# A change to a kernel

A Trainium2 kernel in Tile for eight cores. Each change is traced through the code before it is run; then its result is given, and at the end why.

## The inputs

From the reference program:

~~~python
kernel_name = 'mk_xattn_ffn_d1_seqx_r2_380688'
~~~

The reference program's inputs, by name, type and shape, before any split over the cores:

~~~text
x: bfloat16 [8, 512, 1024]
ctx_512: bfloat16 [8, 512, 256]
L0_ffn_select_weight: bfloat16 [8, 1024, 8]
L0_ffn_select_mean_diff: bfloat16 [8, 1024]
L0_ffn_imp_center: bfloat16 [8]
L0_ffn_imp_slope: bfloat16 [8]
L0_ffn_lora_update: bfloat16 [8, 1024, 8]
L0_ffn_lora_degen: bfloat16 [8, 1024, 8]
L0_ffn_bias_w: bfloat16 [8, 1024]
L0_ffn_debias_w: bfloat16 [8, 1024]
~~~

## The kernel

This version passes the check below.

~~~python
from contextlib import ExitStack
import concourse.bass as bass
from concourse import mybir
from concourse.kernels.custom_comms.operand import get_peer_info
from concourse.libnrt import ArmIdentity
BF = mybir.dt.bfloat16
F32 = mybir.dt.float32
ALU = mybir.AluOpType
ACTF = mybir.ActivationFunctionType
AX = mybir.AxisListType
ET = mybir.EngineType
E = 1024
EPS = 1e-5
SCALE = 1.0 / (32.0 ** 0.5)
CHUNKS = [(0, 1), (128, 1), (256, 1), (384, 1)]
def input_shard_spec():
    s = (("core_a", "core_b", "hbm"), None, None)
    return {"x": s, "ctx_512": s}
def chip(arm):
    base = int(arm) - int(arm) % 8
    by_rank = {a.logical % 8: a.pa for a in (ArmIdentity(base + j, n=512) for j in range(8))}
    return [by_rank[r] for r in range(8)]
def kernel(tc, ins, outs):
    nc = tc.nc
    x, ctx = ins["x"], ins["ctx_512"]
    out = outs[0]
    st = ExitStack()
    const = st.enter_context(tc.sbuf_pool(name="const", bufs=1))
    work = st.enter_context(tc.sbuf_pool(name="work", bufs=3))
    ptp = st.enter_context(tc.sbuf_pool(name="ptp", bufs=8))
    ps_s = st.enter_context(tc.psum_pool(name="ps_s", bufs=3))
    ps_o = st.enter_context(tc.psum_pool(name="ps_o", bufs=1))
    ps_m = st.enter_context(tc.psum_pool(name="ps_m", bufs=1))
    x_sb = [const.tile([128, E], BF, name=f"x_sb{i}") for i in range(4)]
    c_sb = const.tile([128, 4, 256], BF, name="c_sb")
    nc.sync.dma_start(out=x_sb[0][:, 0:512], in_=x[0, 0:128, 0:512])
    nc.scalar.dma_start(out=x_sb[0][:, 512:1024], in_=x[0, 0:128, 512:1024])
    nc.sync.dma_start(out=c_sb[:], in_=ctx[0].rearrange("(p c) e -> p c e", p=128))
    for qc in range(1, 4):
        nc.sync.dma_start(out=x_sb[qc][:], in_=x[0, qc * 128:(qc + 1) * 128, :])
    w_raw = const.tile([128, 8, 4, 16], BF, name="w_raw")
    u_raw = const.tile([128, 8, 4, 16], BF, name="u_raw")
    g_raw = const.tile([128, 8, 4, 16], BF, name="g_raw")
    mdb = const.tile([24, E], BF, name="mdb")
    dgT = const.tile([72, E], BF, name="dgT")
    nc.sync.dma_start(out=mdb[0:8, :], in_=ins["L0_ffn_select_mean_diff"][:, :])
    nc.sync.dma_start(out=mdb[8:16, :], in_=ins["L0_ffn_debias_w"][:, :])
    nc.sync.dma_start(out=mdb[16:24, :], in_=ins["L0_ffn_bias_w"][:, :])
    for t_, nm in ((w_raw, "L0_ffn_select_weight"), (u_raw, "L0_ffn_lora_update"), (g_raw, "L0_ffn_lora_degen")):
        nc.sync.dma_start(out=t_[:].rearrange("p n j r -> p (n j) r"),
                          in_=ins[nm].ap().rearrange("n (j p b) s -> p (n j) (b s)", j=4, b=2))
    cen_b = const.tile([128, 8], BF, name="cen_b")
    slp_b = const.tile([128, 8], BF, name="slp_b")
    nc.sync.dma_start(out=cen_b[:], in_=ins["L0_ffn_imp_center"].ap().rearrange("(o n) -> o n", o=1).broadcast_to([128, 8]))
    nc.sync.dma_start(out=slp_b[:], in_=ins["L0_ffn_imp_slope"].ap().rearrange("(o n) -> o n", o=1).broadcast_to([128, 8]))
    xres = []
    for ci, (t0, s) in enumerate(CHUNKS):
        if s == 1:
            xres.append(x_sb[ci])
            continue
        n, fs = 128 // s, E // s
        xr = const.tile([128, fs], BF, name=f"xr{ci}")
        for i in range(s):
            nc.sync.dma_start(out=xr[i * n:(i + 1) * n, :], in_=x[0, t0:t0 + n, i * fs:(i + 1) * fs])
        xres.append(xr)
    ident = const.tile([128, 128], BF, name="ident")
    nc.gpsimd.memset(ident[:], 1.0)
    nc.gpsimd.affine_select(out=ident[:], in_=ident[:], compare_op=ALU.is_equal, fill=0.0, base=0,
                            pattern=[[-1, 128]], channel_multiplier=1)
    mhalf = const.tile([128, 1], F32, name="mhalf")
    nc.gpsimd.memset(mhalf[:], -0.5)
    zed = const.tile([128, 256], BF, name="zed")
    nc.vector.memset(zed[:], 0.0)
    kT = const.tile([128, 2, 4, 128], BF, name="kT")
    v_sb = const.tile([128, 4, 8, 33], BF, name="v_sb")
    nc.gpsimd.memset(v_sb[:], 1.0)
    qT = [const.tile([128, 8, 128], BF, name=f"qT{i}") for i in range(4)]
    def rstd(ve):
        rs = work.tile([128, 1], F32, tag="rs", name="rs")
        nc.gpsimd.tensor_tensor(out=rs[:], in0=ve[:], in1=mhalf[:], op=ALU.pow)
        return rs
    def prep_q(c):
        stt = work.tile([128, 2, 6], F32, tag="bst", name="bst")
        for hf in range(2):
            nc.vector.bn_stats(out=stt[:, hf, :], in_=x_sb[c][:, hf * 512:(hf + 1) * 512])
            if c and not hf:
                yield
        mv = work.tile([128, 2], F32, tag="mv", name="mv")
        nc.vector.bn_aggr(out=mv[:], in_=stt[:])
        ve = work.tile([128, 1], F32, tag="ve", name="ve")
        nc.vector.tensor_scalar_add(ve[:], mv[:, 1:2], EPS)
        rs = rstd(ve)
        yield
        q = [None, None]
        def norm(half):
            q[half] = work.tile([128, 4, 4, 32], BF, tag=f"q{half}", name="q")
            nc.vector.tensor_scalar(
                out=q[half][:].rearrange("p g v d -> p v g d"),
                in0=x_sb[c][:, half * 512:(half + 1) * 512].rearrange("p (v g d) -> p v g d", v=4, g=4),
                scalar1=mv[:, 0:1], scalar2=rs[:, 0:1], op0=ALU.subtract, op1=ALU.mult)
        def trans(half):
            pq = ps_m.tile([128, 4, 128], BF, tag="m", name="pq")
            for g in range(4):
                nc.tensor.transpose(pq[:, g, :], q[half][:, g].rearrange("p v d -> p (v d)"), ident[:])
            nc.vector.tensor_copy(qT[c][:, half * 4:half * 4 + 4, :], pq[:])
        if c == 0:
            norm(0)
            trans(0)
            norm(1)
            yield
            trans(1)
            yield
            return
        yield
        norm(0)
        norm(1)
        yield
        yield
        trans(0)
        yield
        trans(1)
        yield
    pk = [ps_s.tile([128, 4, 128], BF, tag="s", name=f"pk{i}") for i in range(2)]
    pw = ps_s.tile([128, 256], F32, tag="s", name="pw")
    def warm(k):
        for _ in range(k):
            nc.tensor.matmul(pw[:], lhsT=zed[:, 0:128], rhs=zed[:], start=True, stop=True)
    def prep_k(half):
        for t in range(4):
            nc.tensor.transpose(pk[half][:, t, :], c_sb[:, t, half * 128:(half + 1) * 128], ident[:])
    def copy_k(half, copy):
        copy(kT[:, half], pk[half][:])
    wall = const.tile([128, 8, 8, 17], BF, name="wall")
    crow = const.tile([2, 136], BF, name="crow")
    ones2 = const.tile([2, 128], BF, name="ones2")
    nc.vector.memset(ones2[:], 1.0)
    cen_s = const.tile([128, 8], F32, name="cen_s")
    blk = {}
    def prep_ffn():
        nc.gpsimd.tensor_copy(wall[:, :, :, 0:8].rearrange("p k n s -> p n k s"),
                              w_raw[:].rearrange("p n j (b s) -> p n (j b) s", b=2))
        yield
        pm = ps_m.tile([128, 8, 24], BF, tag="m", name="pm")
        mv_ = mdb[:].rearrange("n (j p b) -> n j b p", j=4, b=2)
        for kb in range(8):
            nc.tensor.transpose(pm[:, kb, :], mv_[:, kb // 2, kb % 2, :], ident[0:24, 0:24])
        mdT = const.tile([128, 8, 24], BF, name="mdT")
        nc.vector.tensor_copy(mdT[:], pm[:])
        yield
        nc.gpsimd.tensor_scalar(out=wall[:, :, :, 8], in0=mdT[:, :, 0:8], scalar1=-2.0, scalar2=None, op0=ALU.mult)
        nc.gpsimd.tensor_copy(wall[:, :, :, 9:17].rearrange("p k n s -> p n k s"),
                              u_raw[:].rearrange("p n j (b s) -> p n (j b) s", b=2))
        msk = const.tile([16, 8, 17], F32, name="msk")
        nc.gpsimd.memset(msk[:], -1.0)
        nc.gpsimd.memset(msk[:, :, 8:9], -0.5)
        yield
        nc.gpsimd.affine_select(out=msk[:, :, 0:9], in_=msk[:, :, 0:9], compare_op=ALU.is_equal, fill=0.0, base=0,
                                pattern=[[-1, 8], [0, 9]], channel_multiplier=1)
        nc.gpsimd.affine_select(out=msk[:, :, 9:17], in_=msk[:, :, 9:17], compare_op=ALU.is_equal, fill=0.0, base=-8,
                                pattern=[[-1, 8], [0, 8]], channel_multiplier=1)
        ones16 = const.tile([16, 2], F32, name="ones16")
        nc.gpsimd.memset(ones16[:], 1.0)
        yield
        gal = const.tile([128, 8, 8, 9], BF, name="gal")
        nc.gpsimd.tensor_copy(gal[:, :, :, 0:8].rearrange("p k n h -> p n k h"),
                              g_raw[:].rearrange("p n j (b h) -> p n (j b) h", b=2))
        nc.gpsimd.tensor_copy(gal[:, :, :, 8], mdT[:, :, 16:24])
        yield
        yield
        pc = ps_m.tile([16, 8, 17], F32, tag="m", name="pc")
        for kb in range(8):
            nc.tensor.matmul(pc[:].rearrange("p n s -> p (n s)"), lhsT=mdT[:, kb, 0:16],
                             rhs=wall[:, kb].rearrange("p n s -> p (n s)"), start=(kb == 0), stop=(kb == 7))
        cm = const.tile([16, 8, 17], F32, name="cm")
        nc.vector.tensor_tensor(out=cm[:], in0=pc[:], in1=msk[:], op=ALU.mult)
        yield
        yield
        pb = ps_m.tile([2, 136], F32, tag="m", name="pb")
        nc.tensor.matmul(pb[:], lhsT=ones16[:], rhs=cm[:].rearrange("p n s -> p (n s)"), start=True, stop=True)
        chi = const.tile([2, 136], BF, name="chi")
        nc.vector.tensor_copy(chi[:], pb[:])
        nc.vector.scalar_tensor_tensor(out=crow[:], in0=chi[:], scalar=selrow[:, 0:1], in1=pb[:],
                                       op0=ALU.mult, op1=ALU.add)
        yield
        for hf in range(2):
            pd = ps_m.tile([72, 4, 128], BF, tag="m", name="pd")
            for kk in range(4):
                nc.tensor.transpose(pd[:, kk, :], gal[:, hf * 4 + kk].rearrange("p n h -> p (n h)"), ident[:])
            nc.vector.tensor_copy(dgT[:, hf * 512:hf * 512 + 512].rearrange("h (j p b) -> h j b p", j=2, b=2),
                                  pd[:].rearrange("h (j b) p -> h j b p", b=2))
            yield
        nc.gpsimd.tensor_tensor(out=cen_s[:], in0=cen_b[:], in1=slp_b[:], op=ALU.mult)
        for s in sorted({s_ for _, s_ in CHUNKS if s_ > 1}):
            n = 128 // s
            b = const.tile([128, 128], F32, name=f"blk{s}")
            nc.gpsimd.memset(b[:], 0.0)
            for dl in range(-(s - 1), s):
                nc.gpsimd.affine_select(out=b[:], in_=b[:], compare_op=ALU.not_equal, fill=1.0 / s, base=dl * n,
                                        pattern=[[-1, 128]], channel_multiplier=1)
                yield
            blk[s] = b
        yield
    prio = const.tile([128, 8], F32, name="prio")
    nc.gpsimd.iota(prio[:], pattern=[[-1, 8]], base=8, channel_multiplier=0, allow_small_or_imprecise_dtypes=True)
    selrow = const.tile([2, 1], F32, name="selrow")
    nc.gpsimd.iota(selrow[:], pattern=[[0, 1]], base=0, channel_multiplier=-1, allow_small_or_imprecise_dtypes=True)
    NCH = len(CHUNKS)
    za = [const.tile([128, 8, 9], F32, name=f"za{ci}") for ci in range(NCH)]
    for ci in range(NCH):
        nc.vector.memset(za[ci][:, :, 8:9], 1.0)
    x2 = [const.tile([128, E // s], F32, name=f"x2_{ci}") for ci, (t0, s) in enumerate(CHUNKS)]
    gat = [const.tile([128, 8, E // s], BF, name=f"gat{ci}") for ci, (t0, s) in enumerate(CHUNKS)]
    bst2 = [const.tile([128, 2 // s, 6], F32, name=f"bst2_{ci}") for ci, (t0, s) in enumerate(CHUNKS)]
    class Round:
        def __init__(self, ci, half, gp, left):
            self.ci, self.half, self.gp, self.left, self.po = ci, half, gp, left, None
    def groups():
        for ci, (t0, s) in enumerate(CHUNKS):
            if s == 1:
                for half in range(2):
                    for gp in range(2):
                        r = Round(ci, half, gp, 2)
                        for gi in range(2):
                            yield ci, r, half, gp * 2 + gi, 1
            else:
                for gp in range(2):
                    r = Round(ci, 0, gp, 2)
                    for half in range(2):
                        yield ci, r, half, gp * 2, 2
    def qk_exp(u):
        ci, r, half, g0, ng = u
        t0, s = CHUNKS[ci]
        n = 128 // s
        qc, off = t0 // 128, t0 % 128
        sc = [ps_s.tile([128, 2, 4, ng, n], F32, tag="s", name="sc") for _ in range(2)]
        for t in range(4):
            for kvl in range(4):
                b = kvl * 32
                nc.tensor.matmul(sc[kvl // 2][:, kvl % 2, t], lhsT=kT[b:b + 32, half, t, :],
                                 rhs=qT[qc][b:b + 32, half * 4 + g0:half * 4 + g0 + ng, off:off + n],
                                 start=True, stop=True, tile_position=(b, 0))
        pts = []
        for i in range(2):
            pt = ptp.tile([128, 2, 4, ng, n], BF, tag="pt", name="pt")
            nc.scalar.activation(out=pt[:].rearrange("p a b c d -> p (a b c d)"),
                                 in_=sc[i][:].rearrange("p a b c d -> p (a b c d)"), func=ACTF.Exp, scale=SCALE)
            pts.append(pt)
        return pts
    def pv(u, pts):
        ci, r, half, g0, ng = u
        t0, s = CHUNKS[ci]
        n = 128 // s
        if r.po is None:
            r.po = ps_o.tile([128, 8, 33], F32, tag="o", name="po")
        part = half if s == 2 else 0
        for kvl in range(4):
            for gi in range(ng):
                slot = kvl * 2 + (g0 + gi) % 2
                for t in range(4):
                    nc.tensor.matmul(r.po[part * n:part * n + n, slot, :], lhsT=pts[kvl // 2][:, kvl % 2, t, gi, :],
                                     rhs=v_sb[:, t, half * 4 + kvl, :], start=(t == 0), stop=(t == 3),
                                     tile_position=(0, part * n))
        r.left -= 1
        if r.left:
            return None
        rc = work.tile([128, 8], F32, tag="rc", name="rc")
        nc.vector.reciprocal(rc[:], r.po[:, :, 32])
        on = work.tile([128, 8, 32], F32, tag="on", name="on")
        nc.vector.tensor_tensor(out=on[:], in0=r.po[:, :, 0:32],
                                in1=rc[:].unsqueeze(2).broadcast_to([128, 8, 32]), op=ALU.mult)
        def fv(ap):
            hb = r.half * 512
            return ap[:, hb:hb + 512].rearrange("p (k g d) -> p k g d", k=4, g=2)[:, :, r.gp, :]
        eng = nc.vector if ci == len(CHUNKS) - 1 else nc.gpsimd
        eng.tensor_tensor(out=fv(x2[ci]), in0=fv(xres[ci]), in1=on[:].rearrange("p (k g) d -> p k (g d)", g=2),
                          op=ALU.add)
        if r.gp == 0:
            return None
        def stats():
            nc.vector.bn_stats(out=bst2[ci][:, r.half, :], in_=x2[ci][:, r.half * 512:r.half * 512 + 512])
        return stats
    tail = [False]
    lock = [None]
    def pst(shape, dt, name):
        if tail[0]:
            return ps_s.tile(shape, dt, tag="s", name=name)
        return ps_m.tile(shape, dt, tag="m", name=name)
    def ffn(ci, cc):
        t0, s = CHUNKS[ci]
        n, fs, nb = 128 // s, E // s, 8 // s
        mv = work.tile([128, 2], F32, tag="mv2", name="mv2")
        nc.vector.bn_aggr(out=mv[:], in_=bst2[ci][:])
        ve = work.tile([128, 1], F32, tag="ve2", name="ve2")
        if s == 1:
            mean = mv[:, 0:1]
            nc.vector.tensor_scalar_add(ve[:], mv[:, 1:2], EPS)
        else:
            nc.vector.scalar_tensor_tensor(out=mv[:, 1:2], in0=mv[:, 0:1], scalar=mv[:, 0:1], in1=mv[:, 1:2],
                                           op0=ALU.mult, op1=ALU.add)
            yield
            pmv = pst([128, 2], F32, "pmv")
            nc.tensor.matmul(pmv[:], lhsT=blk[s][:], rhs=mv[:], start=True, stop=True)
            mvc = work.tile([128, 2], F32, tag="mvc", name="mvc")
            nc.vector.tensor_copy(mvc[:], pmv[:])
            mean = mvc[:, 0:1]
            nc.vector.scalar_tensor_tensor(out=ve[:], in0=mvc[:, 0:1], scalar=mvc[:, 0:1], in1=mvc[:, 1:2],
                                           op0=ALU.mult, op1=ALU.subtract)
            nc.vector.tensor_scalar(out=ve[:], in0=ve[:], scalar1=-1.0, scalar2=EPS, op0=ALU.mult, op1=ALU.add)
        rs = rstd(ve)
        hh = work.tile([128, 1], F32, tag="hh", name="hh")
        nc.vector.reciprocal(hh[:], ve[:])
        nc.vector.tensor_scalar(out=hh[:], in0=hh[:], scalar1=-E * EPS, scalar2=float(E), op0=ALU.mult, op1=ALU.add)
        yield
        yield
        h = work.tile([128, fs], BF, tag="h", name="h")
        nc.vector.tensor_scalar(out=h[:], in0=x2[ci][:], scalar1=mean, scalar2=rs[:, 0:1],
                                op0=ALU.subtract, op1=ALU.mult)
        yield
        yield
        hv = h[:].rearrange("t (j p b) -> t j b p", p=128, b=2)
        hT = work.tile([128, nb, 128], BF, tag="hT", name="hT")
        for l0 in range(0, nb, 4):
            ph = pst([128, 4, 128], BF, "ph")
            for lb in range(l0, l0 + 4):
                nc.tensor.transpose(ph[:, lb - l0, :], hv[:, lb // 2, lb % 2, :], ident[:])
            nc.vector.tensor_copy(hT[:, l0:l0 + 4], ph[:])
            yield
        pr = pst([128, 8, 17], F32, "pr")
        lock[0] = ci
        for i in range(s):
            nc.tensor.matmul(pr[i * n:i * n + n].rearrange("p n s -> p (n s)"), lhsT=ones2[:, 0:n], rhs=crow[:],
                             start=True, stop=False, tile_position=(0, i * n))
        for kb in range(8):
            src, lb = kb // nb, kb % nb
            for i in range(s):
                nc.tensor.matmul(pr[i * n:i * n + n].rearrange("p n s -> p (n s)"),
                                 lhsT=hT[:, lb, src * n:src * n + n],
                                 rhs=wall[:, kb].rearrange("p n s -> p (n s)"), start=False, stop=(kb == 7),
                                 tile_position=(0, i * n))
            if kb == 3 and not tail[0]:
                yield
        df = work.tile([128, 8, 8], F32, tag="df", name="df")
        nc.vector.tensor_copy(df[:], pr[:, :, 0:8])
        den = work.tile([128, 8], F32, tag="den", name="den")
        nc.vector.tensor_scalar_add(den[:], pr[:, :, 8], hh[:, 0:1])
        nc.vector.tensor_copy(za[ci][:, :, 0:8], pr[:, :, 9:17])
        lock[0] = None
        yield
        nc.vector.tensor_tensor(out=df[:], in0=df[:], in1=df[:], op=ALU.mult)
        nc.vector.reciprocal(den[:], den[:])
        num = work.tile([128, 8], F32, tag="num", name="num")
        nc.vector.tensor_reduce(out=num[:], in_=df[:], axis=AX.X, op=ALU.add)
        nc.vector.tensor_tensor(out=den[:], in0=den[:], in1=slp_b[:], op=ALU.mult)
        nc.vector.tensor_tensor(out=num[:], in0=num[:], in1=den[:], op=ALU.mult)
        nc.vector.tensor_tensor(out=num[:], in0=num[:], in1=cen_s[:], op=ALU.subtract)
        yield
        yield
        ez = work.tile([128, 8], F32, tag="ez", name="ez")
        nc.scalar.activation(out=ez[:], in_=num[:], func=ACTF.Exp, scale=-1.0)
        yield
        yield
        dd = work.tile([128, 8], F32, tag="dd", name="dd")
        nc.vector.tensor_scalar_add(dd[:], ez[:], 1.0)
        dm = work.tile([128, 1], F32, tag="dm", name="dm")
        nc.vector.tensor_reduce(out=dm[:], in_=dd[:], axis=AX.X, op=ALU.min)
        oh = work.tile([128, 8], F32, tag="oh", name="oh")
        nc.vector.scalar_tensor_tensor(out=oh[:], in0=dd[:], scalar=dm[:, 0:1], in1=prio[:],
                                       op0=ALU.is_equal, op1=ALU.mult)
        gm = work.tile([128, 1], F32, tag="gm", name="gm")
        nc.vector.reciprocal(gm[:], dm[:])
        cm = work.tile([128, 1], F32, tag="cm", name="cm")
        nc.vector.tensor_reduce(out=cm[:], in_=oh[:], axis=AX.X, op=ALU.max)
        om = work.tile([128, 1], F32, tag="om", name="om")
        nc.gpsimd.tensor_scalar(out=om[:], in0=gm[:], scalar1=-1.0, scalar2=1.0, op0=ALU.mult, op1=ALU.add)
        dg = work.tile([128, 128], BF, tag="dg", name="dg")
        nc.gpsimd.tensor_scalar(out=dg[:], in0=ident[:], scalar1=om[:, 0:1], scalar2=None, op0=ALU.mult)
        nc.vector.tensor_scalar(out=oh[:], in0=oh[:], scalar1=cm[:, 0:1], scalar2=gm[:, 0:1],
                                op0=ALU.is_equal, op1=ALU.mult)
        z = work.tile([128, 72], BF, tag="z", name="z")
        nc.vector.tensor_tensor(out=z[:].rearrange("p (n s) -> p n s", s=9), in0=za[ci][:],
                                in1=oh[:].unsqueeze(2).broadcast_to([128, 8, 9]), op=ALU.mult)
        yield
        yield
        pz = pst([72, n], BF, "pz")
        nc.tensor.transpose(pz[:], z[0:n, :], ident[0:n, 0:n])
        zT = work.tile([72, n], BF, tag="zT", name="zT")
        nc.vector.tensor_copy(zT[:], pz[:])
        yield
        y = gat[ci]
        for c0 in range(0, fs, 512):
            w = min(512, fs)
            pf = pst([128, w], F32, "pf")
            for i in range(s):
                nc.tensor.matmul(pf[i * n:i * n + n, :], lhsT=zT[:], rhs=dgT[:, i * fs + c0:i * fs + c0 + w],
                                 start=True, stop=False, tile_position=(0, i * n))
            nc.tensor.matmul(pf[:], lhsT=dg[:], rhs=h[:, c0:c0 + w], start=False, stop=True)
            nc.vector.tensor_tensor(out=y[:, 0, c0:c0 + w], in0=pf[:], in1=x2[ci][:, c0:c0 + w], op=ALU.add)
            yield
        for arm in tc.SwitchCoreId([ET.Pool], n=256):
            rank = arm.logical % 8
            pas = chip(arm)
            if rank == 0:
                cc.wait_entry_barrier(synchronizes=[y[:, 1:8, :]])
                cc.wait_inc(cc.sems[ci], sum(get_peer_info(pas[r], pas[0]).peer_dma_mask.bit_count()
                                             for r in range(1, 8)), acquire=[y[:, 1:8, :]])
            else:
                p = get_peer_info(arm.pa, pas[0])
                cc.remote_dma(y[:, rank, :], y[:, 0, :], remote_sem=cc.sems[ci], pid=p.peer_pid,
                              routing_id=p.peer_routing_id, dma_engine_mask=p.peer_dma_mask)
        for arm in tc.SwitchCoreId([ET.SP], n=256):
            if arm.logical % 8 == 0:
                for i in range(s):
                    nc.sync.dma_start(out=out[:, t0:t0 + n, i * fs:(i + 1) * fs].rearrange("r t f -> t r f"),
                                      in_=y[i * n:i * n + n, :, :])
        yield
    with tc.collective(replica_groups=[list(range(8))], shared_outs=[g[:, 1:8, :] for g in gat], sems=NCH) as cc:
        lanes = {"w": [], "q": []}
        def step(key):
            if lock[0] is not None and lock[0] != key:
                return
            while lanes.get(key):
                try:
                    next(lanes[key][0])
                    return
                except StopIteration:
                    lanes[key].pop(0)
            lanes.pop(key, None)
        man = tc.manual_schedule(engines={ET.PE, ET.Activation, ET.DVE, ET.Pool})
        man.__enter__()
        pq0 = prep_q(0)
        next(pq0)
        warm(9)
        prep_k(0)
        copy_k(0, nc.scalar.copy)
        nc.gpsimd.tensor_copy(v_sb[:, :, :, 0:32], c_sb[:].rearrange("p c (k d) -> p c k d", d=32))
        prep_k(1)
        copy_k(1, nc.scalar.copy)
        next(pq0)
        lanes["w"] += [prep_ffn()]
        lanes["q"] += [pq0, prep_q(1)]
        us = list(groups())
        D = 2
        pts = []
        last = {}
        for k, u in enumerate(us):
            last[u[0]] = k
        todo = []
        for k in range(len(us) + D):
            if k < len(us):
                pts.append(qk_exp(us[k]))
            else:
                tail[0] = True
            if k in (9, 17):
                lanes["q"] = [prep_q(2 if k == 9 else 3)]
            f = pv(us[k - D], pts[k - D]) if k >= D else None
            for rr in range(2):
                for key in list(lanes):
                    if key != "q" or rr == 0:
                        step(key)
                if rr == 0:
                    for g_ in todo:
                        g_()
                    todo = [f] if f else []
            if k >= D:
                ci = us[k - D][0]
                if last[ci] == k - D:
                    for g_ in todo:
                        g_()
                    todo = []
                    lanes[ci] = [ffn(ci, cc)]
            if k == len(us) - 1:
                man.__exit__(None, None, None)
        while lanes:
            for key in list(lanes):
                step(key)
    st.close()
~~~

## The check

Each version is built for the chip and then run in the instruction-level simulator with its race detector on. The run must end, and the outputs must be finite and agree with the reference within bounds. A version can fail by a data race, a semaphore race, a deadlock, NaN or inf, wrong values, a read of memory that it has not written, or a refusal by the build. The simulator fills memory that was never written with NaN and refuses most reads of bytes that still belong to an earlier tile. Tile gives a tile its slot at its first write; tiles of one tag take their slots in the order in which the code first writes them, while other ready work may be reordered; a deadlock over slots is found when the kernel is built.

## Change 1, to the kernel above

~~~diff
--- before.py
+++ after.py
@@ -12,6 +12,7 @@
 E = 1024
 EPS = 1e-5
 SCALE = 1.0 / (32.0 ** 0.5)
+KMAX2 = (75.0 / (32.0 * SCALE)) ** 2
 CHUNKS = [(0, 1), (128, 1), (256, 1), (384, 1)]
 def input_shard_spec():
     s = (("core_a", "core_b", "hbm"), None, None)
@@ -27,6 +28,7 @@
     st = ExitStack()
     const = st.enter_context(tc.sbuf_pool(name="const", bufs=1))
     work = st.enter_context(tc.sbuf_pool(name="work", bufs=3))
+    fx = st.enter_context(tc.sbuf_pool(name="fx", bufs=2))
     ptp = st.enter_context(tc.sbuf_pool(name="ptp", bufs=8))
     ps_s = st.enter_context(tc.psum_pool(name="ps_s", bufs=3))
     ps_o = st.enter_context(tc.psum_pool(name="ps_o", bufs=1))
@@ -34,8 +36,8 @@
     x_sb = [const.tile([128, E], BF, name=f"x_sb{i}") for i in range(4)]
     c_sb = const.tile([128, 4, 256], BF, name="c_sb")
     nc.sync.dma_start(out=x_sb[0][:, 0:512], in_=x[0, 0:128, 0:512])
-    nc.scalar.dma_start(out=x_sb[0][:, 512:1024], in_=x[0, 0:128, 512:1024])
-    nc.sync.dma_start(out=c_sb[:], in_=ctx[0].rearrange("(p c) e -> p c e", p=128))
+    nc.scalar.dma_start(out=c_sb[:], in_=ctx[0].rearrange("(p c) e -> p c e", p=128))
+    nc.sync.dma_start(out=x_sb[0][:, 512:1024], in_=x[0, 0:128, 512:1024])
     for qc in range(1, 4):
         nc.sync.dma_start(out=x_sb[qc][:], in_=x[0, qc * 128:(qc + 1) * 128, :])
     w_raw = const.tile([128, 8, 4, 16], BF, name="w_raw")
@@ -130,6 +132,77 @@
             nc.tensor.transpose(pk[half][:, t, :], c_sb[:, t, half * 128:(half + 1) * 128], ident[:])
     def copy_k(half, copy):
         copy(kT[:, half], pk[half][:])
+    blk4 = const.tile([128, 4], BF, name="blk4")
+    nc.gpsimd.memset(blk4[:], 1.0)
+    nc.gpsimd.affine_select(out=blk4[:], in_=blk4[:], compare_op=ALU.is_ge, fill=0.0, base=0,
+                            pattern=[[-32, 4]], channel_multiplier=1)
+    nc.gpsimd.affine_select(out=blk4[:], in_=blk4[:], compare_op=ALU.is_ge, fill=0.0, base=31,
+                            pattern=[[32, 4]], channel_multiplier=-1)
+    ksq = [const.tile([128, 4, 128], BF, name=f"ksq{i}") for i in range(2)]
+    unsafe = const.tile([1, 1], mybir.dt.int32, name="unsafe")
+    def k_norms():
+        nrm = ps_s.tile([128, 2, 4, 4], F32, tag="s", name="nrm")
+        for half in range(2):
+            for t in range(4):
+                nc.tensor.matmul(nrm[:, half, t, :], lhsT=ksq[half][:, t, :], rhs=blk4[:], start=True, stop=True)
+        m1 = work.tile([128, 1], BF, tag="m1", name="m1")
+        nc.vector.tensor_reduce(out=m1[:], in_=nrm[:].rearrange("p a b c -> p (a b c)"), axis=AX.X, op=ALU.max)
+        pm1 = ps_s.tile([1, 128], BF, tag="s", name="pm1")
+        nc.tensor.transpose(pm1[:], m1[:], ident[:])
+        m2 = work.tile([1, 1], F32, tag="m2", name="m2")
+        nc.vector.tensor_reduce(out=m2[:], in_=pm1[:], axis=AX.X, op=ALU.max)
+        nc.vector.tensor_scalar(out=unsafe[:], in0=m2[:], scalar1=KMAX2, scalar2=None, op0=ALU.is_gt)
+    def exact_attention():
+        for c in range(4):
+            stt = fx.tile([128, 2, 6], F32, tag="bst", name="bst")
+            for hf in range(2):
+                nc.vector.bn_stats(out=stt[:, hf, :], in_=x_sb[c][:, hf * 512:(hf + 1) * 512])
+            mv = fx.tile([128, 2], F32, tag="mv", name="mv")
+            nc.vector.bn_aggr(out=mv[:], in_=stt[:])
+            ve = fx.tile([128, 1], F32, tag="ve", name="ve")
+            nc.vector.tensor_scalar_add(ve[:], mv[:, 1:2], EPS)
+            rs = fx.tile([128, 1], F32, tag="rs", name="rs")
+            nc.gpsimd.tensor_tensor(out=rs[:], in0=ve[:], in1=mhalf[:], op=ALU.pow)
+            for half in range(2):
+                q = fx.tile([128, 4, 4, 32], BF, tag=f"q{half}", name="q")
+                nc.vector.tensor_scalar(
+                    out=q[:].rearrange("p g v d -> p v g d"),
+                    in0=x_sb[c][:, half * 512:(half + 1) * 512].rearrange("p (v g d) -> p v g d", v=4, g=4),
+                    scalar1=mv[:, 0:1], scalar2=rs[:, 0:1], op0=ALU.subtract, op1=ALU.mult)
+                pq = ps_m.tile([128, 4, 128], BF, tag="m", name="pq")
+                for g in range(4):
+                    nc.tensor.transpose(pq[:, g, :], q[:, g].rearrange("p v d -> p (v d)"), ident[:])
+                qx = fx.tile([128, 4, 128], BF, tag="qx", name="qx")
+                nc.vector.tensor_copy(qx[:], pq[:])
+                for g in range(4):
+                    for kvl in range(4):
+                        b, kv = kvl * 32, half * 4 + kvl
+                        sx = ps_s.tile([128, 512], F32, tag="s", name="sx")
+                        nc.tensor.matmul(sx[:], lhsT=qx[b:b + 32, g, :],
+                                         rhs=kT[b:b + 32, half].rearrange("p c k -> p (c k)"),
+                                         start=True, stop=True, tile_position=(b, 0))
+                        nm = fx.tile([128, 1], F32, tag="nm", name="nm")
+                        nc.vector.tensor_reduce(out=nm[:], in_=sx[:], axis=AX.X, op=ALU.max)
+                        nc.vector.tensor_scalar(out=nm[:], in0=nm[:], scalar1=-SCALE, scalar2=None, op0=ALU.mult)
+                        px = fx.tile([128, 4, 128], BF, tag="px", name="px")
+                        nc.scalar.activation(out=px[:].rearrange("p c k -> p (c k)"), in_=sx[:], func=ACTF.Exp,
+                                             scale=SCALE, bias=nm[:, 0:1])
+                        pp = ps_m.tile([128, 4, 128], BF, tag="m", name="pp")
+                        for t in range(4):
+                            nc.tensor.transpose(pp[:, t, :], px[:, t, :], ident[:])
+                        pxT = fx.tile([128, 4, 128], BF, tag="pxT", name="pxT")
+                        nc.vector.tensor_copy(pxT[:], pp[:])
+                        ox = ps_o.tile([128, 33], F32, tag="o", name="ox")
+                        for t in range(4):
+                            nc.tensor.matmul(ox[:], lhsT=pxT[:, t, :], rhs=v_sb[:, t, kv, :],
+                                             start=(t == 0), stop=(t == 3))
+                        rx = fx.tile([128, 1], F32, tag="rx", name="rx")
+                        nc.vector.reciprocal(rx[:], ox[:, 32:33])
+                        xc = x_sb[c][:, kv * 128 + g * 32:kv * 128 + g * 32 + 32]
+                        nc.vector.scalar_tensor_tensor(out=xc, in0=ox[:, 0:32], scalar=rx[:, 0:1], in1=xc,
+                                                       op0=ALU.mult, op1=ALU.add)
+        nc.vector.memset(kT[:], 0.0)
+        nc.vector.memset(v_sb[:, :, :, 0:32], 0.0)
     wall = const.tile([128, 8, 8, 17], BF, name="wall")
     crow = const.tile([2, 136], BF, name="crow")
     ones2 = const.tile([2, 128], BF, name="ones2")
@@ -209,7 +282,8 @@
     for ci in range(NCH):
         nc.vector.memset(za[ci][:, :, 8:9], 1.0)
     x2 = [const.tile([128, E // s], F32, name=f"x2_{ci}") for ci, (t0, s) in enumerate(CHUNKS)]
-    gat = [const.tile([128, 8, E // s], BF, name=f"gat{ci}") for ci, (t0, s) in enumerate(CHUNKS)]
+    PIECES = [[(0, E)]] * (NCH - 1) + [[(c0, 256) for c0 in range(0, E, 256)]]
+    gat = [[const.tile([128, 8, w], BF, name=f"gat{ci}_{c0}") for c0, w in PIECES[ci]] for ci in range(NCH)]
     bst2 = [const.tile([128, 2 // s, 6], F32, name=f"bst2_{ci}") for ci, (t0, s) in enumerate(CHUNKS)]
     class Round:
         def __init__(self, ci, half, gp, left):
@@ -386,34 +460,34 @@
         zT = work.tile([72, n], BF, tag="zT", name="zT")
         nc.vector.tensor_copy(zT[:], pz[:])
         yield
-        y = gat[ci]
-        for c0 in range(0, fs, 512):
-            w = min(512, fs)
-            pf = pst([128, w], F32, "pf")
-            for i in range(s):
-                nc.tensor.matmul(pf[i * n:i * n + n, :], lhsT=zT[:], rhs=dgT[:, i * fs + c0:i * fs + c0 + w],
-                                 start=True, stop=False, tile_position=(0, i * n))
-            nc.tensor.matmul(pf[:], lhsT=dg[:], rhs=h[:, c0:c0 + w], start=False, stop=True)
-            nc.vector.tensor_tensor(out=y[:, 0, c0:c0 + w], in0=pf[:], in1=x2[ci][:, c0:c0 + w], op=ALU.add)
-            yield
-        for arm in tc.SwitchCoreId([ET.Pool], n=256):
-            rank = arm.logical % 8
-            pas = chip(arm)
-            if rank == 0:
-                cc.wait_entry_barrier(synchronizes=[y[:, 1:8, :]])
-                cc.wait_inc(cc.sems[ci], sum(get_peer_info(pas[r], pas[0]).peer_dma_mask.bit_count()
-                                             for r in range(1, 8)), acquire=[y[:, 1:8, :]])
-            else:
-                p = get_peer_info(arm.pa, pas[0])
-                cc.remote_dma(y[:, rank, :], y[:, 0, :], remote_sem=cc.sems[ci], pid=p.peer_pid,
-                              routing_id=p.peer_routing_id, dma_engine_mask=p.peer_dma_mask)
-        for arm in tc.SwitchCoreId([ET.SP], n=256):
-            if arm.logical % 8 == 0:
-                for i in range(s):
-                    nc.sync.dma_start(out=out[:, t0:t0 + n, i * fs:(i + 1) * fs].rearrange("r t f -> t r f"),
-                                      in_=y[i * n:i * n + n, :, :])
-        yield
-    with tc.collective(replica_groups=[list(range(8))], shared_outs=[g[:, 1:8, :] for g in gat], sems=NCH) as cc:
+        for pi, (c0, w) in enumerate(PIECES[ci]):
+            y = gat[ci][pi]
+            for c1 in range(0, w, 512):
+                w1 = min(w, 512)
+                pf = pst([128, w1], F32, "pf")
+                nc.tensor.matmul(pf[:], lhsT=zT[:], rhs=dgT[:, c0 + c1:c0 + c1 + w1], start=True, stop=False)
+                nc.tensor.matmul(pf[:], lhsT=dg[:], rhs=h[:, c0 + c1:c0 + c1 + w1], start=False, stop=True)
+                nc.vector.tensor_tensor(out=y[:, 0, c1:c1 + w1], in0=pf[:], in1=x2[ci][:, c0 + c1:c0 + c1 + w1],
+                                        op=ALU.add)
+                yield
+            sem = cc.sems[ci + pi]
+            for arm in tc.SwitchCoreId([ET.Pool], n=256):
+                rank = arm.logical % 8
+                pas = chip(arm)
+                if rank == 0:
+                    cc.wait_entry_barrier(synchronizes=[y[:, 1:8, :]])
+                    cc.wait_inc(sem, sum(get_peer_info(pas[r], pas[0]).peer_dma_mask.bit_count()
+                                         for r in range(1, 8)), acquire=[y[:, 1:8, :]])
+                else:
+                    p = get_peer_info(arm.pa, pas[0])
+                    cc.remote_dma(y[:, rank, :], y[:, 0, :], remote_sem=sem, pid=p.peer_pid,
+                                  routing_id=p.peer_routing_id, dma_engine_mask=p.peer_dma_mask)
+            for arm in tc.SwitchCoreId([ET.SP], n=256):
+                if arm.logical % 8 == 0:
+                    nc.sync.dma_start(out=out[:, t0:t0 + n, c0:c0 + w].rearrange("r t f -> t r f"), in_=y[:])
+        yield
+    with tc.collective(replica_groups=[list(range(8))], shared_outs=[g[:, 1:8, :] for gs in gat for g in gs],
+                       sems=sum(len(p) for p in PIECES)) as cc:
         lanes = {"w": [], "q": []}
         def step(key):
             if lock[0] is not None and lock[0] != key:
@@ -434,8 +508,14 @@
         copy_k(0, nc.scalar.copy)
         nc.gpsimd.tensor_copy(v_sb[:, :, :, 0:32], c_sb[:].rearrange("p c (k d) -> p c k d", d=32))
         prep_k(1)
+        for hf in range(2):
+            nc.scalar.activation(out=ksq[hf][:], in_=pk[hf][:], func=ACTF.Square)
         copy_k(1, nc.scalar.copy)
         next(pq0)
+        k_norms()
+        flag = nc.values_load(unsafe[0:1, 0:1], engines={ET.PE, ET.Activation, ET.DVE, ET.Pool}, min_val=0, max_val=1)
+        with tc.If(flag > 0, preferred_fallthrough_block=False):
+            exact_attention()
         lanes["w"] += [prep_ffn()]
         lanes["q"] += [pq0, prep_q(1)]
         us = list(groups())
@@ -452,15 +532,15 @@
                 tail[0] = True
             if k in (9, 17):
                 lanes["q"] = [prep_q(2 if k == 9 else 3)]
+            for key in list(lanes):
+                if key != "q":
+                    step(key)
             f = pv(us[k - D], pts[k - D]) if k >= D else None
-            for rr in range(2):
-                for key in list(lanes):
-                    if key != "q" or rr == 0:
-                        step(key)
-                if rr == 0:
-                    for g_ in todo:
-                        g_()
-                    todo = [f] if f else []
+            for g_ in todo:
+                g_()
+            todo = [f] if f else []
+            for key in list(lanes):
+                step(key)
             if k >= D:
                 ci = us[k - D][0]
                 if last[ci] == k - D:
~~~

### Trace

1. The hunks in order.
- `KMAX2` is added.
- Pool `fx` (bufs=2) is added.
- The `c_sb` load moves to the ACT queue, and the second half of `x_sb[0]` moves to SP.
- New constants `blk4`, `ksq`, `unsafe`; new functions `k_norms` (tag `s`) and `exact_attention` (tags `s`, `m`, `o`, pool `fx`).
- `gat` becomes a list of pieces; chunk 3 gets four of width 256.
- The `ffn` output loop runs per piece, with `cc.sems[ci + pi]`. `shared_outs` and `sems` follow.
- Before the lanes: two Square activations, `k_norms()`, `values_load`, and a `tc.If`.
- In the main loop the non-q lanes step before `pv`, and all lanes step after it.

2. Loads. The same bytes of `x_sb[0]` and `c_sb` are still written by DMA into whole tiles, and Tile orders `bn_stats` and `prep_k` behind them. The queue choice changes timing only.

3. `blk4`. The first select keeps p - 32j >= 0 and the second keeps 31 - p + 32j >= 0, so column j is one on partitions 32j to 32j+31. All [128,4] elements come from the memset. GpSimd touches SBUF only.

4. PSUM slots of tag `s` (three). First writes run `pw` (warm), `pk0`, `pk1`, then `nrm`, then `pm1`. `nrm` needs the slot of `pw`, whose last access is a warm matmul earlier on PE. `pm1` needs the slot of `pk0`, whose last readers are `copy_k(0, ...)` and Square of `pk[0]`, both issued on ACT before `k_norms`. Neither waits on `pm1`, so no slot cycle forms. The pools hold 3+1+1 banks of 8.

5. `nrm` values. Each [128,4] piece gets one matmul with `start=True`; 2*4 pieces fill all 32 columns. Does a later start in the same bank harm an earlier piece? The Trainium skill's PSUM page says first_mm clears bits and leaves data, and no piece accumulates. `m1` reads all 32, bf16 out through max, which sums nothing. `pm1` is bf16 like `m1`, with 128 elements and unit step, so the two-slot transpose write is aligned. `m2` covers 128, and `unsafe` is 0 or 1 in int32. Every byte is written before its read.

6. Which branch runs? SCALE*32 = 5.657, so KMAX2 = 13.26^2, about 176. A 32-wide key of unit-normal context has squared norm near 32, with maxima well below 176. The input routine itself is left out. With a larger context the branch would run, so it is checked too.

7. `exact_attention`. `q` and `qx` follow `prep_q`'s layout. `sx` is [128,512] fp32, one bank. `lhsT` and `rhs` both start at partition b, with position (b,0). `nm` = -SCALE*max. `pp` takes the single `m` slot after `pq` was copied to `qx`; `ox` takes the single `o` slot after its reader finishes. `scalar_tensor_tensor` has one PSUM tensor input. Column kv*128+g*32 matches the "v g d" view. Does the later ordinary path add attention twice? `kT` and the value columns become zero while column 32 stays one, so `on` is 0/512 and `x2` equals the updated x. `qT[0]` half 0 made earlier is finite and harmless against zero `kT`.

8. Flag. `values_load` names PE, ACT, DVE and Pool; the body issues on exactly these. `unsafe` is written by DVE under that name, so Tile sees the dependence. Live tiles across the block (`mv`, `rs`, `q`) belong to `work`, while the body allocates SBUF from `fx`, so none is displaced.

9. Query lane. Could the new stepping leave `qT` unwritten at `qk_exp`? `pq0` has two steps behind it; k=0 runs `trans(1)`. At k=1 it ends and `prep_q(1)` begins; its sixth yield (trans 0) is at k=6 and its seventh (trans 1) at k=7. Chunk 1 starts at k=8.
`prep_q(2)` starts at k=9. `ffn(0)` is added at k=9 and steps twice from k=10; its seventh yield, with the lock set, now falls in the first pass of k=13. The second pass visits "q" before key 0, so "q" is refused there once. The old order stepped "q" first. The yields become k=12 fourth, k=14 fifth, k=15 sixth, k=16 seventh. Half 0 is needed at k=16 and half 1 at k=20. The k=17 replacement drops only an exhausted body.
`prep_q(3)`: k=17 first, k=20 fourth, k=21 refused by `ffn(1)`, k=23 trans 0, k=24 trans 1. They are needed at k=24 and k=28, and k=23's step precedes `qk_exp` of k=24. The margin is zero trips, yet it holds.

10. Weight lane. `prep_ffn` has twelve yields and a finishing step at two per k, ending at k=6; `ffn(0)` begins at k=10. `wall`, `crow`, `dgT` and `cen_s` are therefore written.

11. Slot `m` across the lock. `pr` is open between the passes of k=13, with `pv` in between. `pv` writes `po` in another pool's bank, so it neither clears `pr`'s bits nor needs its slot. Other lanes are refused by the lock until the copies out of `pr`.

12. `stats`. A round's `f` is queued after its `pv` and run after the next `pv`; at a chunk's last group it is run before `ffn` is created. `bst2` halves 0 and 1 are written before `bn_aggr`.

13. Pieces. Chunks 0-2 use `c1` = 0 and 512, and semaphores 0,1,2. Chunk 3 uses `c0` = 0,256,512,768, w1=256, and semaphores 3 to 6; 3+4=7 are requested. Each wait has its own semaphore, with one sender per peer. Columns of `y[:, 0]` are filled before `remote_dma`, ranks 1-7 before SP reads. Rank 0 waits in piece order, and no peer's send needs rank 0's later output, so no cross-core cycle appears.

14. Space. `gat` keeps 16 KiB per chunk; `fx` adds about 11 KiB and `ksq` 2 KiB. The rough total is near 180 KiB of about 208.

15. Forecast. No fault follows from the steps. The riskiest new access is `qk_exp` at k=24 reading `qT[3]` half 0, closed by `trans(0)` stepped at k=23. The remaining doubt is how the builder treats the conditional inside the manual schedule, which the lines do not show as faulty. A pass is expected.

Verdict before the run: it passes the check (chance of passing: 77 in 100).

### Result

The version passed the check.

## Why change 1 passed

A near version deadlocked:

~~~text
concourse.bass_interp.DeadlockException: Deadlock detected!
Tile q_640 (needed by I-269, BassTileConditionalBlock from kernel.py::515) is waiting for a slot of tag 'q1' of pool 'work' (bufs=3); only 1 of that tag's slots is held (by q_238), but this control-flow block can't start until as many are free as its body uses.
If the tiles on a line above must be live at the same time, raise bufs= for their tag or give some of them another tag.
Core 0, ins I-3198, InstMatmult from kernel.py::311 deadlocked waiting for instruction I-3194, InstMemset from kernel.py::202 to complete in instruction I-3198
[cut]
~~~

From that version to this one (the hunks that bear on the fault; 4 others are left out):

~~~diff
--- before.py
+++ after.py
@@ -29,4 +29,5 @@
     const = st.enter_context(tc.sbuf_pool(name="const", bufs=1))
     work = st.enter_context(tc.sbuf_pool(name="work", bufs=3))
+    fx = st.enter_context(tc.sbuf_pool(name="fx", bufs=2))
     ptp = st.enter_context(tc.sbuf_pool(name="ptp", bufs=8))
     ps_s = st.enter_context(tc.psum_pool(name="ps_s", bufs=3))
@@ -154,14 +155,15 @@
     def exact_attention():
         for c in range(4):
-            stt = work.tile([128, 2, 6], F32, tag="bst", name="bst")
+            stt = fx.tile([128, 2, 6], F32, tag="bst", name="bst")
             for hf in range(2):
                 nc.vector.bn_stats(out=stt[:, hf, :], in_=x_sb[c][:, hf * 512:(hf + 1) * 512])
-            mv = work.tile([128, 2], F32, tag="mv", name="mv")
+            mv = fx.tile([128, 2], F32, tag="mv", name="mv")
             nc.vector.bn_aggr(out=mv[:], in_=stt[:])
-            ve = work.tile([128, 1], F32, tag="ve", name="ve")
+            ve = fx.tile([128, 1], F32, tag="ve", name="ve")
             nc.vector.tensor_scalar_add(ve[:], mv[:, 1:2], EPS)
-            rs = rstd(ve)
+            rs = fx.tile([128, 1], F32, tag="rs", name="rs")
+            nc.gpsimd.tensor_tensor(out=rs[:], in0=ve[:], in1=mhalf[:], op=ALU.pow)
             for half in range(2):
-                q = work.tile([128, 4, 4, 32], BF, tag=f"q{half}", name="q")
+                q = fx.tile([128, 4, 4, 32], BF, tag=f"q{half}", name="q")
                 nc.vector.tensor_scalar(
                     out=q[:].rearrange("p g v d -> p v g d"),
~~~

The place where this change could most easily have broken is the conditional. `with tc.If(flag > 0, preferred_fallthrough_block=False)` opens after the second `next(pq0)`. That call has run `norm(0)`, `trans(0)` and `norm(1)`. The `q1` tile of `work` is therefore written, but its reader `trans(1)` is issued only at k=0, behind the block.

The near version took its `q` tiles in `exact_attention` from `work`, under the same `q1` tag. The message states the rule: the block "can't start until as many are free as its body uses". It reports one slot of `q1` held, by `q_238`. With bufs=3 and one slot held, two were free and too few, so the body, which writes four `q1` tiles, counts all three slots. In the printed code `norm(1)` writes the only `q1` tile of `work` ahead of the block, so `q_238` is that tile; its release needs `trans(1)`, which the manual schedule places after the block, so the two wait on each other. The test precedes the branch, so the flag's value does not matter.

`fx = st.enter_context(tc.sbuf_pool(name="fx", bufs=2))` removes this: the body's SBUF tags belong to a pool that nothing outside the body uses. The PSUM tags the body shares, `s`, `m` and `o`, have no tile with a pending reader there: `pw`, `pk`, `nrm`, `pm1` and the first `pq` all have their last access issued earlier.

On a chip. No chip run of this version is shown, and a pass in the simulator leaves that open.

The trace in hindsight. Step 8 decided it by naming `fx`, but its reason was that "none is displaced"; the real danger was a block waiting for free slots, which it did not name. Its "Live tiles across the block (`mv`, `rs`, `q`)" is false for `mv`, `rs` and the first `q`: `norm(1)` is the last reader of `mv` and `rs`, and `trans(0)` of the first `q`, all before the block. Only the `q1` tile is still needed.

Step 13's "Rank 0 waits in piece order" is loose: `cc.wait_inc` by default executes nothing, and later accesses to the acquired slice of `y` wait.

Step 4's "3+1+1 banks of 8" is false, and harmless: tag `s` also holds `sc`, 2*4*128 fp32 or 4 KiB per partition, so each of its three slots takes two banks and the pools fill 6+1+1, all eight.

The lane counts of steps 9 and 10 hold on recount. Step 6 rests on the omitted input routine. The result settles step 15's doubt about building the conditional inside the manual schedule; the pass does not show that the branch's values were exercised.

To carry over. When a `tc.If` is placed between a tile's write and its last read, check whether the body takes slots of that tile's tag: by the message, the block starts only when as many slots are free as its body uses, whether or not the branch is taken.
